# A change to a kernel

A Trainium2 kernel in raw Bass. Each change is traced through the code before it is run; then its result is given, and at the end why.

## The inputs

From the reference program:

~~~python
kernel_name = 'mk_flamingo_gated_d2_seqx_r4_39e561'
~~~

The reference program's inputs, by name, type and shape:

~~~text
x: float32 [16, 112, 512]
ctx_2048: float32 [16, 375, 512]
g_xattn: float32 [2]
g_ffn: float32 [2]
L0_ffn_SU_ug: float32 [512]
L0_ffn_SU_dp: float32 [2048]
L0_ffn_Wscale_ug: float32 [4096]
L0_ffn_Wscale_dp: float32 [512]
L0_ffn_W_up: float32 [2048, 512]
L0_ffn_W_gate: float32 [2048, 512]
L0_ffn_W_down: float32 [512, 2048]
L1_xattn_Wq: float32 [512, 2048]
L1_xattn_Wk: float32 [512, 512]
L1_xattn_Wv: float32 [512, 512]
L1_xattn_Wo: float32 [2048, 512]
L1_xattn_q_norm_w: float32 [128]
L1_xattn_k_norm_w: float32 [128]
L1_ffn_Wa: float32 [512, 1536]
L1_ffn_Wp: float32 [512, 512]
L1_ffn_w_std: float32 [16]
L1_ffn_w_rec: float32 [16]
~~~

## The kernel

This version passes the check below. Parts that the changes do not touch are left out, as marked.

~~~python
from contextlib import ExitStack
import concourse.bass as bass
from concourse import mybir
F32 = mybir.dt.float32
F32R = mybir.dt.float32r
U8 = mybir.dt.uint8
ALU = mybir.AluOpType
ACT = mybir.ActivationFunctionType
AX = mybir.AxisListType
B, S, T, D = 16, 112, 375, 512
P = 128
DC = D // P
H = 16
HD = D // H
G = 4
HPG = H // G
KC, KP = 3, P
TP = KC * KP
TAIL = T - (KC - 1) * KP
TE = T + 1
# ... lines 21 to 26 left out
PASSES = ((0, 0), (0, 1), (1, 0))
# ... lines 28 to 46 left out
    def sem(self, name):
        self.semaphores.append(self.nc.alloc_semaphore(f"{self.phase}_{name}"))
        return self.semaphores[-1]
# ... lines 50 to 57 left out
    last = count // 2 - 1
    body((count - 2, 0, last), (count - 1, 1, last), None)
    body((count - 1, 1, last), None, None)
def constants(m):
    return {
# ... lines 63 to 67 left out
        "later": m.sb("later", [S, S], U8),
# ... lines 69 to 76 left out
RAW = 2
# ... lines 78 to 102 left out
def phase_a(nc, keep, io, ab):
    PAIRS = H // 2
# ... lines 105 to 107 left out
    RING, PT_RING, HALVES = 3, 3, G // 2
# ... lines 109 to 111 left out
    with Memory(nc, "a") as m:
# ... lines 113 to 121 left out
        probs = m.sb("probs", [S, RING, 2, TP])
# ... lines 123 to 129 left out
        nmax = m.sb("nmax", [S, 2, H])
        sums = m.sb("sums", [S, 2, H])
# ... lines 132 to 144 left out
        ones, later = m.sb("ones", [P, P]), m.sb("later", [S, S])
        score = m.ps("score", [P, HPG, 512])
# ... lines 147 to 171 left out
        scores_ready, masked, max_done, probs_ready = sems("scores_ready", "masked", "max_done", "probs_ready")
# ... lines 173 to 204 left out
        def halves(buffer, h):
            both = buffer.rearrange("p (a two n) -> p a two n", two=2, n=h)
            return both[:, :, 0, :], both[:, :, 1, :]
        def rows(n):
            return slice(HD * n, HD * n + HD)
        @block.sync
        def _(sp):
            def load_ctx(b):
                whole = io["ctx"][b, 0:T - TAIL, :].rearrange("(c p) d -> p c d", p=KP)
                tail = io["ctx"][b, T - TAIL:T, :]
                if b == 0:
# ... lines 216 to 218 left out
                    for part in (slice(0, S), slice(S, TAIL)):
# ... lines 220 to 226 left out
                for part in (slice(0, S), slice(S, TAIL)):
# ... lines 228 to 237 left out
            def load_weights(n):
                src = io["Wv" if n else "Wk"].rearrange("(c p) n -> p c n", p=P)
                for h in range(2):
                    chunks = slice(2 * h, 2 * h + 2)
# ... lines 242 to 256 left out
            def store_job(b, n):
# ... lines 258 to 263 left out
                elif kind == "rotate":
# ... lines 265 to 280 left out
            with nc.allow_non_contiguous_dma(reason="a few words"):
                for n, name in enumerate(("q_norm_w", "k_norm_w")):
                    sp.dma_start(qw[:, n:n + 1], io[name].rearrange("(p a) -> p a", a=1)).then_inc(qw_loaded, 16)
                for n, name in enumerate(("g_xattn", "g_ffn")):
                    row = io[name].rearrange("(a n) -> a n", a=1)
                    sp.dma_start(gate_raw[:, 2 * n:2 * n + 2], row.broadcast_to([P, 2])).then_inc(gates_loaded, 16)
# ... lines 287 to 290 left out
            sp.dma_start(signs[:, :], io["SU_ug"].rearrange("(a n) -> a n", a=1).broadcast_to([S, D])).then_inc(signs_loaded, 16)
# ... lines 292 to 294 left out
            sp.dma_start(ab["down_scale"][:, :], row.broadcast_to([P, D])).then_inc(ab["scales_loaded"], 16)
# ... lines 296 to 342 left out
        def _(pool):
# ... lines 344 to 351 left out
            pool.affine_select(out=later[:, :], in_=ones[0:S, 0:S], compare_op=ALU.is_gt, fill=0.0,
# ... lines 353 to 377 left out
            def rotate_output(b):
# ... lines 379 to 382 left out
                for stage in range(2):
                    (first, second), (sums_, differences) = halves(z[:, stage, :], P << stage), halves(z[:, 1 - stage, :], P << stage)
# ... lines 385 to 387 left out
            def rotate_down(b, n):
# ... lines 389 to 393 left out
                (first, second), out = halves(down[:, stage % 2, :], P << stage), halves(down[:, 1 - stage % 2, :], P << stage)[part]
# ... lines 395 to 420 left out
        def _(act):
            def weights_hi(n):
                for h in range(2):
                    chunks = slice(2 * h, 2 * h + 2)
# ... lines 425 to 434 left out
            def exps(b, n):
                t = PAIRS * b + n
                act.wait_ge(max_done, t + 1)
                if t >= RING:
                    act.wait_ge(turned_ready, 2 * (t - RING) + 2)
                for i in range(2):
                    h = 2 * n + i
                    last = act.activation(probs[:, t % RING, i, 0:T], score[0:S, h % HPG, 0:T], ACT.Exp, bias=nmax[:, b % 2, h:h + 1],
                                          accum_out=sums[:, b % 2, h:h + 1])
                last.then_inc(probs_ready, 1)
            def probs_copy(b, n):
                act.wait_ge(turned_ready, 2 * (PAIRS * b + n) + 1)
                k, half = divmod(PAIRS * b + n, 2)
                act.activation(pT[:, k % PT_RING, :, 2 * half, :], turned[0:KP, 0:KC * S].rearrange("p (c s) -> p c s", c=KC),
# ... lines 449 to 505 left out
            for b in range(B + 1):
                cur, before, after = b < B, 0 < b <= B, b + 1 < B
                for n in range(PAIRS):
# ... lines 509 to 531 left out
                    elif after:
# ... lines 533 to 562 left out
        def _(dve):
            dve.sem_inc(kn_done, 1)
            dve.memset(ctx[96:P, 0, KC - 1, :], 0.0).then_inc(padded, 1)
            dve.memset(score[0:S, :, 512 - S:512], -10000.0).then_inc(lowest_set, 1)
            dve.memset(ctx[96:P, 1:CTX, KC - 1, :], 0.0).then_inc(padded, 1)
            dve.memset(probs[:, :, :, T:TP], 0.0).then_inc(probs_padded, 1)
            dve.wait_ge(lowest_set, 1)
            def weights_lo(n, h):
                dve.wait_ge(w_hi, 2 * n + h + 1)
                chunks, cols = slice(2 * h, 2 * h + 2), slice(n * D, (n + 1) * D)
                dve.tensor_tensor(w[1][:, chunks, cols], w_raw[:, n, chunks, :], f32(w[0][:, chunks, cols]), ALU.subtract).then_inc(w_split, 1)
# ... lines 574 to 578 left out
            def ctx_lo(b, c):
                dve.wait_ge(kT_hi, KC * b + c + 1)
                src = ctx_bank(b, c)[:, 0:DC * KP].rearrange("p (c k) -> p c k", c=DC)
                cols = slice(c * KP, (c + 1) * KP)
                dve.tensor_tensor(kT[1][:, b % 2, :, cols], src, f32(kT[0][:, b % 2, :, cols]), ALU.subtract).then_inc(kT_split, 1)
# ... lines 584 to 587 left out
            def maximum(b, n):
                t = PAIRS * b + n + 1
                pair = slice(2 * n % HPG, 2 * n % HPG + 2)
                dve.wait_ge(scores_ready, (t + 1) // 2)
                dve.copy_predicated(score[0:S, pair, T - S:T], keep["later"][:, :].unsqueeze(1).broadcast_to([S, 2, S]),
                                    score[0:S, pair, 512 - S:512]).then_inc(masked, 1)
                dve.wait_ge(masked, t)
                dve.tensor_reduce(nmax[:, b % 2, 2 * n:2 * n + 2], score[0:S, pair, 0:T], axis=AX.X, op=ALU.max, negate=True).then_inc(max_done, 1)
            def probs_copy(b, n):
                dve.wait_ge(turned_ready, 2 * (PAIRS * b + n) + 2)
                k, half = divmod(PAIRS * b + n, 2)
                dve.tensor_copy(pT[:, k % PT_RING, :, 2 * half + 1, :], turned[0:KP, 0:KC * S].rearrange("p (c s) -> p c s", c=KC)).then_inc(pT_second, 1)
            def sum_keys(b, c):
                dve.wait_ge(squared, KC * b + c + 1)
                dve.tensor_reduce(ssq[:, :], squares[:, :].rearrange("p (g d) -> p g d", g=G), axis=AX.X, op=ALU.add).then_inc(ssq_done, 1)
            def scale_keys(b, c):
                dve.wait_ge(rk_done, KC * b + c + 1)
                dve.wait_ge(kt_turned, KC * b + c + 1)
                dve.tensor_tensor(kn[:, :].rearrange("p (g d) -> p g d", g=G), keys[0:KP, :].rearrange("p (g d) -> p g d", g=G),
                                  rk[:, :].unsqueeze(2).broadcast_to([KP, G, P]), ALU.mult).then_inc(kn_done, 1)
            def reciprocals(b):
                dve.wait_ge(probs_ready, PAIRS * b + PAIRS)
                dve.reciprocal(rsum[:, :], sums[:, b % 2, :]).then_inc(rsum_done, 1)
# ... lines 611 to 613 left out
            def gated(b):
# ... lines 615 to 618 left out
                dve.tensor_tensor(tmp[:, :].rearrange("p (h d) -> p h d", h=H), outp[0:S, :].rearrange("p (h d) -> p h d", h=H),
                                  rgate[:, :].unsqueeze(2).broadcast_to([S, H, HD]), ALU.mult).then_inc(tmp_done, 1)
# ... lines 621 to 642 left out
            def hadamard(stage):
# ... lines 644 to 650 left out
                (first, second), (sums_, differences) = halves(source, 1 << stage), halves(target, 1 << stage)
# ... lines 652 to 658 left out
            dve.tensor_copy(keep["later"][:, :], later[:, :]).then_inc(later_set, 1)
# ... lines 660 to 673 left out
            for b in range(B + 1):
                cur, before, after = b < B, 0 < b <= B, b + 1 < B
                for n in range(PAIRS):
# ... lines 677 to 684 left out
                    if n % 2 == 0:
                        if cur and n + 2 < PAIRS:
                            maximum(b, n + 2)
                        elif after:
# ... lines 689 to 711 left out
                    if n % 2 == 0:
                        if cur and n + 3 < PAIRS:
                            maximum(b, n + 3)
                        elif after:
# ... lines 716 to 733 left out
        def _(pe):
# ... lines 735 to 737 left out
            def free_out(*use):
# ... lines 739 to 744 left out
                elif kind == "keys":
                    pe.wait_ge(k_out, KC * b + i + 1)
                elif kind == "back":
                    pe.wait_ge(tmp_done, b + 1)
                elif kind == "job":
# ... lines 750 to 752 left out
                elif kind == "ctx":
                    pe.wait_ge(kT_split, KC * b + i + 1)
                elif kind == "queries":
# ... lines 756 to 780 left out
            def scores(b, g):
                if b == 0 and g == 0:
                    pe.wait_ge(lowest_set, 1)
                else:
                    pe.wait_ge(probs_ready, PAIRS * b + 2 * g)
                if g == 0:
                    pe.wait_ge(q_split, b + 1)
                    pe.wait_ge(kT_split, KC * b + KC)
                for m, (s, r) in enumerate(PASSES):
                    for j in range(HPG):
                        last = pe.matmul(score[0:S, j, 0:TE], qT[s][rows(j), b % 2, g, :], kT[r][rows(j), b % 2, g, 0:TE],
                                         start=m == 0, stop=m == len(PASSES) - 1)
                last.then_inc(scores_ready, 1)
            def project(b, what, c, first, end):
                bank, ready = (keys, k_ready) if what == "k" else (values, v_ready)
                cols = slice(0, D) if what == "k" else slice(D, 2 * D)
                if first == 0:
# ... lines 798 to 803 left out
                    elif c < 2 and b + 1 < B:
                        pe.wait_ge(kT_split, KC * (b + 1) + 2 * c + 1)
                    elif b or c:
                        pe.wait_ge(v_out, KC * b + c)
                passes = [(s, r, k) for s, r in PASSES for k in range(DC)]
# ... lines 809 to 811 left out
                for n, (s, r, k) in enumerate(passes):
                    if first <= n < end:
# ... lines 814 to 817 left out
                        last = pe.matmul(bank[0:KP, :], kT[s][:, b % 2, k, c * KP:(c + 1) * KP], w[r][:, k, cols],
# ... lines 819 to 827 left out
            def turn_probs(b, n, i):
                t = PAIRS * b + n
                if i == 0:
                    pe.wait_ge(probs_ready, t + 1)
# ... lines 832 to 837 left out
                for c in range(KC):
                    last = pe.transpose(turned[0:KP, c * S:(c + 1) * S], probs[:, t % RING, i, c * KP:(c + 1) * KP], ident[0:S, 0:S])
                last.then_inc(turned_ready, 1)
            def weigh(b, m):
# ... lines 842 to 844 left out
                for i in range(2):
                    g = 2 * m + i
                    for c in range(KC):
                        for j in range(HPG):
                            h = HPG * g + j
                            last = pe.matmul(outp[rows(j), i * S:(i + 1) * S], ctx[:, b % CTX, c, h * HD:(h + 1) * HD],
# ... lines 851 to 858 left out
            def run_job(b, n):
# ... lines 860 to 866 left out
                elif kind == "down":
# ... lines 868 to 894 left out
            scores(0, 0)
            project(0, "k", 0, 0, 6)
            for b in range(B + 1):
                cur, before, after = b < B, 0 < b <= B, b + 1 < B
                for n in range(PAIRS):
                    if n % 2 == 0:
                        if cur and n + 2 < PAIRS:
                            scores(b, n // 2 + 1)
                        elif after:
                            scores(b + 1, 0)
# ... lines 905 to 970 left out
def phase_b(nc, keep, io, ab, bq):
# ... lines 972 to 990 left out
    with Memory(nc, "b") as m:
# ... lines 992 to 1003 left out
        head_raw, head_clip, head_scale, half = (
# ... lines 1005 to 1041 left out
        def _(sp):
# ... lines 1043 to 1045 left out
            def load_turned(g):
# ... lines 1047 to 1049 left out
                cols = slice(P * first_tile[g], P * first_tile[g + 1])
                for n in range(2):
                    sp.dma_start(f32(turned(n, g)[:, :, 0:TILES[g] * P]), io["xt"][n, :, :, cols]).then_inc(xt_loaded[g], 16)
# ... lines 1053 to 1083 left out
            for n, name in enumerate(("w_std", "w_rec")):
                with nc.allow_non_contiguous_dma(reason="a few words"):
                    sp.dma_start(head_raw[:, n, :], io[name].rearrange("(a n) -> a n", a=1).broadcast_to([P, H])).then_inc(head_loaded, 16)
# ... lines 1087 to 1093 left out
            def load_next():
# ... lines 1095 to 1100 left out
                for n in range(G):
                    cols = slice(n * D, (n + 1) * D)
                    sp.dma_start(next_w[:, :, cols], io["Wq"].rearrange("(c p) n -> p c n", p=P)[:, :, cols]).then_inc(bq["wq_loaded"][n], 16)
# ... lines 1104 to 1112 left out
        def _(pool):
# ... lines 1114 to 1137 left out
            pool.memset(half, 0.5).then_inc(halved, 1)
            pool.wait_ge(halved, 1)
            pool.wait_ge(clipped, 1)
            pool.tensor_tensor(head_scale, head_clip, half, ALU.pow).then_inc(head_scaled, 1)
# ... lines 1142 to 1186 left out
        def _(dve):
# ... lines 1188 to 1191 left out
            def clip_scales():
                dve.wait_ge(head_loaded, 32)
                dve.tensor_scalar(head_clip, head_raw, CLIP, None, ALU.max).then_inc(clipped, 1)
                dve.tensor_scalar(swap[:, :, :], head_raw[:, 1, :].unsqueeze(2).broadcast_to([P, H, R]), THRESHOLD, None, ALU.is_gt).then_inc(swapped, 1)
            def columns(n, width):
                return wa[:, n * D:(n + 1) * D].rearrange("p (h d) -> p h d", h=H)[:, :, width]
            def order_weights(c):
                dve.wait_ge(head_scaled, 1)
                dve.wait_ge(wa_loaded, 16 * c + 16)
                for n, first in enumerate((QL, KL)):
                    dve.tensor_tensor(low[:, n, :, :], wa_raw[:, first:first + H * R].rearrange("p (h r) -> p h r", h=H),
                                      head_scale[:, 1, :].unsqueeze(2).broadcast_to([P, H, R]), ALU.mult).then_inc(low_done, 1)
                if c:
                    dve.wait_ge(wa_stored, 16 * c)
                for n, first in enumerate((QS, KS)):
                    dve.tensor_tensor(columns(n, slice(0, DS)), wa_raw[:, first:first + H * DS].rearrange("p (h d) -> p h d", h=H),
                                      head_scale[:, 0, :].unsqueeze(2).broadcast_to([P, H, DS]), ALU.mult).then_inc(wa_scaled, 1)
                dve.wait_ge(low_done, 2 * c + 2)
                for n in range(2):
                    dve.tensor_copy(columns(n, slice(DS, HD)), low[:, n, :, :]).then_inc(wa_placed, 1)
# ... lines 1212 to 1214 left out
                for n in range(2):
                    dve.copy_predicated(columns(n, slice(DS, HD)), swap[:, :, :], low[:, 1 - n, :, :]).then_inc(wa_done, 1)
# ... lines 1217 to 1272 left out
        def _(pe):
            def project(t):
# ... lines 1275 to 1281 left out
                for n, out in ((1, gate[p]), (0, up[p])):
                    if t == LATE + 2 and n == 0:
                        pe.wait_ge(xr_split, 1)
                    for k, (s, r) in enumerate(PASSES):
                        for d in range(DC):
                            last = pe.matmul(out[:, 0:width], wu[s][:, p, n, d, :], turned(r, g)[:, d, 0:width],
                                             start=k == 0 and d == 0, stop=k == len(PASSES) - 1 and d == DC - 1)
                last.then_inc(gu_ready, 1)
            def reduce(t):
# ... lines 1291 to 1297 left out
                for b in range(TILES[g]):
                    for k, (s, r) in enumerate(PASSES):
                        last = pe.matmul(y[b][:, :], hT[s][:, p, b * P:(b + 1) * P], wd[r][:, p, :],
                                         start=c == 0 and k == 0, stop=c == IC - 1 and k == len(PASSES) - 1)
# ... lines 1302 to 1326 left out
def phase_c_queries(nc, keep, io, wo, bq, qd):
    TILES = B * S // P
    LAG = 2
# ... lines 1330 to 1332 left out
    with Memory(nc, "q") as m:
# ... lines 1334 to 1363 left out
        def _(sp):
            def load_x(b, p, half):
# ... lines 1366 to 1368 left out
            def body(before, cur, after):
# ... lines 1370 to 1387 left out
                if before:
                    b, p, half = before
# ... lines 1390 to 1393 left out
        def _(pool):
            def deviations(b, p, half):
# ... lines 1396 to 1410 left out
        def _(act):
# ... lines 1412 to 1416 left out
            def head(cur):
                b, p, half = cur
                act.wait_ge(x_turned, b + 1)
                act.activation(xT[0][:, p, :, :], x_bank[:, 0:DC * P].rearrange("p (c s) -> p c s", c=DC), ACT.Copy).then_inc(x_hi, 1)
            def copy_queries(b, p, half, n):
                t = G * b + n + 1
                act.wait_ge(q_turned, t + 2)
                act.wait_ge(q_stored[p], 16 * half + 16)
                act.activation(qT[:, p, G * n:G * n + G, :], t_bank[n % 2][:, 0:G * P].rearrange("p (h s) -> p h s", h=G),
                               ACT.Copy).then_inc(q_copied, 1)
            def body(before, cur, after):
                for n in range(G):
# ... lines 1429 to 1434 left out
                    if n == (SPLIT_WO if cur else 0) and before:
                        h, p, half = before
                        act.wait_ge(wo_loaded[p], 16 * half + 16)
# ... lines 1438 to 1448 left out
        def _(dve):
# ... lines 1450 to 1456 left out
            def moments(b, p, half):
                dve.wait_ge(x_loaded[p], 16 * half + 16)
# ... lines 1459 to 1465 left out
            def normalize(b, p, half):
# ... lines 1467 to 1469 left out
            def x_lo(b, p, half):
# ... lines 1471 to 1478 left out
            def sum_squares(b, n):
                t = G * b + n + 1
                dve.wait_ge(squared, t)
                dve.tensor_reduce(ssq[:, n % 2, :], squares[:, :].rearrange("p (h d) -> p h d", h=G), axis=AX.X, op=ALU.add).then_inc(ssq_done, 1)
            def scale(b, n):
# ... lines 1484 to 1486 left out
                dve.tensor_tensor(qn[:, n % 2, :].rearrange("p (h d) -> p h d", h=G), q_bank[n][:, :].rearrange("p (h d) -> p h d", h=G),
                                  rq[:, n % 2, :].unsqueeze(2).broadcast_to([P, G, XHD]), ALU.mult).then_inc(qn_done, 1)
# ... lines 1489 to 1511 left out
        def _(pe):
# ... lines 1513 to 1521 left out
            def project(b, p, n):
# ... lines 1523 to 1525 left out
                for k, (s, r) in enumerate(PASSES):
                    for c in range(DC):
                        last = pe.matmul(q_bank[n][:, :], xT[s][:, p, c, :], weights(r, n)[:, c, :],
                                         start=k == 0 and c == 0, stop=k == len(PASSES) - 1 and c == DC - 1)
# ... lines 1530 to 1549 left out
def phase_c_attention(nc, keep, io, wo, qd, cd):
    HEADS = B * H
    GROUPS = B * G
    SLOTS = HEADS // 2
    AHEAD, RING = 4, 4
    LAG = 6
# ... lines 1556 to 1558 left out
    def tile_at(s):
        first = G
        for i, n in enumerate(SPREAD):
# ... lines 1562 to 1566 left out
    def pieces(b):
        first = b * S % TOKENS
        n = min(S, TOKENS - first)
        return [(slice(0, n), slice(first, first + n))] + ([(slice(n, S), slice(0, S - n))] if n < S else [])
    def finished(u):
        i, heads = tile_at((u - LAG) // 2)
        return i if u % 2 == 0 and i is not None and heads[-1] == H - 1 else None
    with Memory(nc, "c") as m:
        q_raw, k_raw, v_raw = qd["q_raw"], qd["k_raw"], qd["v_raw"]
        q, k = ([m.sb(f"{name}_{n}", shape, F32R) for n in ("hi", "lo")] for name, shape in (("q", [P, RING, HPG, P]), ("k", [P, RING, KC * P])))
        q, k = [part[:, :, :, 0:S] for part in q], [part[:, :, 0:TE] for part in k]
        v = [m.sb(f"v_{n}", [KP, RING, KC, P], F32R) for n in ("hi", "lo")]
# ... lines 1579 to 1583 left out
        probs = qd["probs"]
        nmax, sums, rsum = (m.sb(n, [S, 2 * H]) for n in ("nmax", "sums", "rsum"))
        m.sb("room", [P, 56])
        oT = [m.sb(f"oT_{n}", [P, H, TOKENS], F32R) for n in ("hi", "lo")]
        score = [m.ps(f"score{n}", [P, 512]) for n in range(AHEAD)]
# ... lines 1589 to 1595 left out
        scores_ready, max_done, probs_ready, rsum_done, scaled = (m.sem(n) for n in ("scores_ready", "max_done", "probs_ready", "rsum_done", "scaled"))
# ... lines 1597 to 1603 left out
        def _(sp):
# ... lines 1605 to 1631 left out
            def load_next():
# ... lines 1633 to 1635 left out
                for n, name in enumerate(WEIGHTS[0:3]):
# ... lines 1637 to 1642 left out
            for t in range(RAW, GROUPS + 9):
# ... lines 1644 to 1648 left out
                if i is not None:
# ... lines 1650 to 1653 left out
        def _(pool):
            def scale(n):
                pool.wait_ge(rsum_done, n + 1)
                pool.tensor_tensor(probs[:, n % AHEAD, 0:T], probs[:, n % AHEAD, 0:T], rsum[:, n % (2 * H):n % (2 * H) + 1].broadcast_to([S, T]),
                                   ALU.mult).then_inc(scaled, 1)
            def values_lo(t):
                pool.wait_ge(v_hi, t + 1)
                pool.tensor_tensor(v[1][:, t % RING, :, :], v_raw[:, t % RAW, :, :], f32(v[0][:, t % RING, :, :]), ALU.subtract).then_inc(v_split, 1)
# ... lines 1662 to 1666 left out
            def queries_lo(t):
                pool.wait_ge(q_hi, t + 1)
                pool.tensor_tensor(q[1][:, t % RING, :, :], q_raw[:, t % RAW, :, :], f32(q[0][:, t % RING, :, :]), ALU.subtract).then_inc(q_split, 1)
            def keys_lo(t):
                pool.wait_ge(k_hi, t + 1)
                pool.tensor_tensor(k[1][:, t % RING, :], k_raw[:, t % RAW, :], f32(k[0][:, t % RING, :]), ALU.subtract).then_inc(k_split, 1)
# ... lines 1673 to 1677 left out
            for u in range(SLOTS + 12):
# ... lines 1679 to 1689 left out
                if i is not None and i < TILES - 1:
                    deviations(i)
        @block.scalar
        def _(act):
            def queries_hi(t):
                act.wait_ge(q_loaded[t % RAW], 16 * (t // RAW) + 16)
                if t >= RING:
                    act.wait_ge(scores_ready, HPG * (t - RING) + HPG)
                act.activation(q[0][:, t % RING, :, :], q_raw[:, t % RAW, :, :], ACT.Copy).then_inc(q_hi, 1)
            def keys_hi(t):
                act.wait_ge(k_loaded[t % RAW], 16 * (t // RAW) + 16)
                if t >= RING:
                    act.wait_ge(scores_ready, HPG * (t - RING) + HPG)
                act.activation(k[0][:, t % RING, :], k_raw[:, t % RAW, :], ACT.Copy).then_inc(k_hi, 1)
            def values_hi(t):
                act.wait_ge(v_loaded[t % RAW], 16 * (t // RAW) + 16)
                if t >= RING:
                    act.wait_ge(out_ready, t - RING + 1)
                act.activation(v[0][:, t % RING, :, :], v_raw[:, t % RAW, :, :], ACT.Copy).then_inc(v_hi, 1)
            def exps(n):
                act.wait_ge(max_done, n + 1)
# ... lines 1711 to 1713 left out
                act.activation(probs[:, n % AHEAD, 0:T], score[n % AHEAD][0:S, 0:T], ACT.Exp, bias=nmax[:, c:c + 1],
                               accum_out=sums[:, c:c + 1]).then_inc(probs_ready, 1)
# ... lines 1716 to 1722 left out
            def out_hi(t):
# ... lines 1724 to 1732 left out
                for tokens, place in pieces(b):
                    last = act.activation(oT[0][:, HPG * g:HPG * g + HPG, place], src[:, :, tokens], ACT.Copy)
# ... lines 1735 to 1743 left out
            for u in range(SLOTS + 3):
# ... lines 1745 to 1760 left out
        def _(dve):
            def keys_lo(t):
                dve.wait_ge(k_hi, t + 1)
                dve.tensor_tensor(k[1][:, t % RING, :], k_raw[:, t % RAW, :], f32(k[0][:, t % RING, :]), ALU.subtract).then_inc(k_split, 1)
            def maximum(n):
                c = n % (2 * H)
                dve.wait_ge(scores_ready, n + 1)
                dve.tensor_reduce(nmax[:, c:c + 1], score[n % AHEAD][0:S, 0:T], axis=AX.X, op=ALU.max, negate=True).then_inc(max_done, 1)
            def reciprocals(n):
                c = n % (2 * H)
                dve.wait_ge(probs_ready, n + 2)
                dve.reciprocal(rsum[:, c:c + 2], sums[:, c:c + 2]).then_inc(rsum_done, 2)
# ... lines 1773 to 1777 left out
            def out_lo(t):
# ... lines 1779 to 1781 left out
                for tokens, place in pieces(b):
                    heads = slice(HPG * g, HPG * g + HPG)
                    last = dve.tensor_tensor(oT[1][:, heads, place], src[:, :, tokens], f32(oT[0][:, heads, place]), ALU.subtract)
# ... lines 1785 to 1803 left out
            dve.memset(probs[:, :, T:TP], 0.0).then_inc(probs_padded, 1)
# ... lines 1805 to 1810 left out
            for u in range(SLOTS + 12):
# ... lines 1812 to 1818 left out
                if u % 2 == 0 and 4 <= u < SLOTS + 3:
                    out_lo((u - 4) // 2)
                i = finished(u - 1)
                if i is not None:
                    finish(i)
                i = finished(u - 3)
                if i is not None and i < TILES - 1:
                    moments(i)
                i = finished(u - 7)
                if i is not None and i < TILES - 1:
                    normalize(i)
        @block.tensor
        def _(pe):
            ident = keep["ident"]
            def scores(n):
                t, j = divmod(n, HPG)
                if j == 0:
                    pe.wait_ge(q_split, t + 1)
                    pe.wait_ge(k_split, t + 1)
                if n >= AHEAD:
                    pe.wait_ge(probs_ready, n - AHEAD + 1)
                for i, (s, r) in enumerate(PASSES):
                    last = pe.matmul(score[n % AHEAD][0:S, 0:TE], q[s][:, t % RING, j, :], k[r][:, t % RING, :],
                                     start=i == 0, stop=i == len(PASSES) - 1)
                last.then_inc(scores_ready, 1)
            def turn(n):
# ... lines 1845 to 1849 left out
                for c in range(KC):
                    last = pe.transpose(turned[n % 2][0:KP, c * S:(c + 1) * S], probs[:, n % AHEAD, c * KP:(c + 1) * KP], ident[0:S, 0:S])
                last.then_inc(turned_ready, 1)
            def weigh(t):
# ... lines 1854 to 1857 left out
                for n, (s, r) in enumerate(PASSES):
                    for c in range(KC):
                        last = pe.matmul(outp[:, 0:HPG * S], v[s][:, t % RING, c, :], pT[r][:, t % 2, c, :, :].rearrange("p j s -> p (j s)"),
                                         start=n == 0 and c == 0, stop=n == len(PASSES) - 1 and c == KC - 1)
                last.then_inc(out_ready, 1)
            def project(s):
                i, heads = tile_at(s)
                for h in heads:
                    place = slice(i * P % TOKENS, i * P % TOKENS + P)
# ... lines 1867 to 1870 left out
                    for n, (s, r) in enumerate(PASSES):
                        last = pe.matmul(y[:, :], oT[s][:, h, place], wo[r][:, h, :], start=h == 0 and n == 0,
                                         stop=h == H - 1 and n == len(PASSES) - 1)
                    last.then_inc(projected, 1)
            for n in range(AHEAD):
                scores(n)
            for u in range(SLOTS + 5):
# ... lines 1878 to 1880 left out
                for n in (2 * u + AHEAD, 2 * u + AHEAD + 1):
                    if n < HEADS:
                        scores(n)
                if u % 2 and 3 <= u < SLOTS + 3:
# ... lines 1885 to 1887 left out
def phase_d(nc, keep, io, qd, cd):
    RING, V_RING = 4, 5
    QUADS = B * G
    SLOTS = QUADS // 2
    SPAN = SLOTS // NG
    V0 = 2 * H * DS
    LOWEST = -3.4028234663852886e38
    SPARE = 256
    scale = float(HD) ** -0.5
    weights = WEIGHTS
    FIRST_BLOCKS = "x0 x1 x2 x3 q0 k0 q1 k1 q2 k2 q3 k3"
    SCORES_AFTER = "q2"
    START = {0: "v0 v1", 1: "v2 v3"}
    SECOND_TURNED = {0: "x0 x1", 1: "x2 x3"}
    TURNED = {-2: "x0", -1: "x1", 0: "x2", 1: "x3"}
    LATER = {2: "q0", 3: "k0 q1", 4: "k1", 5: "q2 k2", 6: "q3", 7: "k3 v0", 8: "v1", 9: "v2 v3"}
# ... lines 1904 to 1909 stand in the diff
            found += [(g, name) for name in (LAST if g == NG - 1 else LATER).get(u - SPAN * (g - 1), "").split()]
        return found
    def turns(u):
        return [(g, name) for g in range(1, NG) for name in (SECOND_TURNED if g == 1 else TURNED).get(u - SPAN * (g - 1), "").split()]
    def weighed(u):
        return [b for b in range(B) if u == 2 * b + 2]
    def finished(u):
        return [b for b in range(B) if u == 2 * b + 2 + (b >= LATE)]
    first_blocks = [(0, name) for name in FIRST_BLOCKS.split()]
    order = first_blocks + [item for u in range(SLOTS) for item in blocks(u) + turns(u)]
    uses = first_blocks + [use for u in range(SLOTS + 2) for use in blocks(u) + [(b, "y") for b in finished(u)] + turns(u)]
    FIRST = len(first_blocks)
# ... lines 1922 to 1925 left out
    def rows(j):
        return slice(HD * j, HD * j + HD)
    with Memory(nc, "f") as m:
# ... lines 1929 to 1938 left out
        probs = m.sb("probs", [S, RING, HPG, S])
        nmax = m.sb("nmax", [S, 2, 2 * HPG])
        sums, rsum = (m.sb(n, [S, RING, HPG]) for n in ("sums", "rsum"))
        pT = m.sb("pT", [S, 2, HPG, S])
        oT = [m.sb(f"oT_{n}", [P, DC, S], F32R) for n in ("hi", "lo")]
        xin, xout = cd["xnorm"][0:S, :, :], cd["xout"][0:S, :, :]
        last_tile = B * S // P - 1
        tile_out, tile_norm = cd["xout"][:, last_tile % 2, :], cd["xnorm"][:, last_tile % 2, :]
        stats = m.sb("stats", [P, 16])
        x_bn, x_mv, x_ve, x_rstd = stats[:, 0:6], stats[:, 6:8], stats[:, 8:9], stats[:, 9:10]
        x_counted, x_moments, x_shifted, x_scaled, n_done = (m.sem(n) for n in ("x_counted", "x_moments", "x_shifted", "x_scaled", "n_done"))
        score = m.ps("score", [P, HPG, 512])
        work = [m.ps(f"work{n}", [P, 512]) for n in range(2)]
        turned, outp = (m.ps(n, [P, 512]) for n in ("turned", "outp"))
        w_loaded = qd["w_loaded"]
        w_hi, w_split, wp_hi, wp_split = (m.sem(n) for n in ("w_hi", "w_split", "wp_hi", "wp_split"))
        xn_loaded = qd["xn_loaded"]
# ... lines 1956 to 1962 stand in the diff
        def bank(g, name):
            n = uses.index((g, name))
            return (*work, turned, outp)[n % 4] if n < FIRST else work[n % 2]
        def weight_of(name):
            n = int(name[1]) + (G if name[0] == "k" else 0)
# ... lines 1968 to 1975 stand in the diff
                if b >= BPG:
                    sp.wait_ge(work_ready, number(b // BPG - 1, "x3"))
                sp.dma_start(xn[b % BPG], io["xn3"][b, :, :]).then_inc(xn_loaded[b % BPG], 16)
            def load_weight(name):
                if name == "v":
                    sp.dma_start(wide_raw[:, :, :], io["Wa"].rearrange("(c p) n -> p c n", p=P)[:, :, V0:V0 + D]).then_inc(w_loaded[name], 16)
                elif name == "p":
                    sp.wait_ge(w_split, weights.index("v") + 1)
                    sp.dma_start(wide_raw[:, :, :], io["Wp"].rearrange("(c p) n -> p c n", p=P)).then_inc(w_loaded[name], 16)
                else:
                    if int(name[1]) >= 2:
                        sp.wait_ge(w_split, weights.index(name[0] + str(int(name[1]) - 2)) + 1)
# ... lines 1988 to 2019 left out
        def _(pool):
            for t in range(QUADS):
                r = t % RING
                pool.wait_ge(rsum_done, t + 1)
                pool.tensor_tensor(probs[:, r, :, :], probs[:, r, :, :], rsum[:, r, :].unsqueeze(2).broadcast_to([S, HPG, S]),
# ... lines 2025 to 2031 left out
        def _(act):
            def output_weights_hi(n):
                act.wait_ge(w_loaded["p"], 16)
                part = slice(n * DC // WP_PARTS, (n + 1) * DC // WP_PARTS)
# ... lines 2036 to 2038 left out
                if name == "v":
                    act.activation(w[0][:, :, 2 * D:], wide_raw[:, :, :], ACT.Copy).then_inc(w_hi, 1)
                else:
                    act.activation(w[0][:, :, weight_of(name)], raw_of(name), ACT.Copy).then_inc(w_hi, 1)
            def item_hi(g, name):
                src, n = bank(g, name), int(name[1])
                act.wait_ge(work_ready, number(g, name))
                if name[0] == "x":
                    act.activation(xT[0][:, g % 2, n, :], src[:, 0:GS], ACT.Copy).then_inc(work_hi, 1)
                elif name[0] == "q":
                    act.activation(q[0][:, g % 2, n, :], src[:, 0:GS], ACT.Copy, scale=scale).then_inc(work_hi, 1)
                elif name[0] == "k":
                    act.activation(k[0][:, g % 2, n, :], src[:, 0:GS], ACT.Copy).then_inc(work_hi, 1)
# ... lines 2052 to 2063 stand in the diff
                if b:
                    act.wait_ge(y_ready, b)
                act.activation(oT[0][:, :, :], outp[:, 0:DC * S].rearrange("p (c s) -> p c s", c=DC), ACT.Copy).then_inc(o_hi, 1)
            weights_hi("q0")
            for name in ("x0", "x1", "x2", "x3"):
                item_hi(0, name)
            weights_hi("k0")
            item_hi(0, "q0")
            weights_hi("q1")
            item_hi(0, "k0")
            weights_hi("k1")
            item_hi(0, "q1")
            weights_hi("q2")
# ... lines 2077 to 2087 left out
            for u in range(SLOTS + 2):
# ... lines 2089 to 2092 left out
                if u + 1 < SLOTS:
# ... lines 2094 to 2100 left out
        def _(dve):
            dve.memset(score[0:S, :, SPARE:SPARE + S], LOWEST).then_inc(lowest_set, 1)
            dve.wait_ge(lowest_set, 1)
            def output_weights_lo(n):
                dve.wait_ge(wp_hi, n + 1)
                part = slice(n * DC // WP_PARTS, (n + 1) * DC // WP_PARTS)
# ... lines 2107 to 2111 left out
                else:
                    dve.tensor_tensor(w[1][:, :, weight_of(name)], raw_of(name), f32(w[0][:, :, weight_of(name)]), ALU.subtract).then_inc(w_split, 1)
            def item_lo(g, name):
                if name[0] == "v":
                    return
                src, n = bank(g, name), int(name[1])
                dve.wait_ge(work_hi, number(g, name))
                if name[0] == "x":
                    dve.tensor_tensor(xT[1][:, g % 2, n, :], src[:, 0:GS], f32(xT[0][:, g % 2, n, :]), ALU.subtract).then_inc(work_lo, 1)
                elif name[0] == "q":
                    dve.scalar_tensor_tensor(out=q[1][:, g % 2, n, :], in0=src[:, 0:GS], scalar=scale, in1=f32(q[0][:, g % 2, n, :]),
                                             op0=ALU.mult, op1=ALU.subtract).then_inc(work_lo, 1)
                elif name[0] == "k":
# ... lines 2125 to 2135 stand in the diff
                dve.reciprocal(rsum[:, t % RING, :], sums[:, t % RING, :]).then_inc(rsum_done, 1)
            def probs_copy(t):
                dve.wait_ge(turned_ready, t + 1)
                dve.tensor_copy(pT[:, t % 2, :, :], turned[0:S, 0:HPG * S].rearrange("p (j s) -> p j s", j=HPG)).then_inc(pT_copied, 1)
            def out_lo(b):
                dve.wait_ge(o_hi, b + 1)
                dve.tensor_tensor(oT[1][:, :, :], outp[:, 0:DC * S].rearrange("p (c s) -> p c s", c=DC), f32(oT[0][:, :, :]),
                                  ALU.subtract).then_inc(o_split, 1)
            def finish(b):
                p = b % 2
                dve.wait_ge(y_ready, b + 1)
                dve.wait_ge(xin_loaded[p], 16 * (b // 2) + 16)
                if b >= 2:
                    dve.wait_ge(x_stored[p], 16 * (b // 2))
                dve.scalar_tensor_tensor(out=xout[:, p, :], in0=bank(b, "y")[0:S, :], scalar=keep["gates"][0:S, 3:4], in1=xin[:, p, :],
# ... lines 2151 to 2166 left out
            item_lo(0, "k2")
            weights_lo("k3")
            reciprocal(0)
            item_lo(0, "q3")
            reciprocal(1)
            item_lo(0, "k3")
            weights_lo("v")
            dve.bn_stats(x_bn[:, :], tile_out).then_inc(x_counted, 1)
            dve.wait_ge(x_counted, 1)
            dve.bn_aggr(x_mv[:, :], x_bn[:, :]).then_inc(x_moments, 1)
            for u in range(SLOTS + 3):
                for b in finished(u - 1):
# ... lines 2179 to 2188 stand in the diff
                    reciprocal(2 * u + 2)
                for g, name in blocks(u)[:1]:
                    item_lo(g, name)
                if u < SLOTS:
                    probs_copy(2 * u + 1)
                if u + 1 < SLOTS:
                    reciprocal(2 * u + 3)
                if u < WP_PARTS:
                    output_weights_lo(u)
                if u == 0:
                    dve.wait_ge(x_scaled, 1)
                    dve.tensor_scalar(tile_norm, tile_out, x_mv[:, 0:1], x_rstd[:, 0:1], ALU.subtract, ALU.mult).then_inc(n_done, 1)
        @block.tensor
        def _(pe):
            ident = keep["ident"]
            def free_bank(g, name):
                n = uses.index((g, name))
                used = n - 4 if n < FIRST else n - 2
                if n in (FIRST, FIRST + 1):
                    used = max(u for u in range(FIRST) if bank(*uses[u]) is work[n % 2])
# ... lines 2209 to 2215 left out
            def run_item(g, name):
                out, n = bank(g, name), int(name[1])
# ... lines 2218 to 2222 left out
                    last.then_inc(work_ready, 1)
                    return
                pe.wait_ge(work_hi, number(g, "x3"))
                if g == 0:
                    pe.wait_ge(w_split, weights.index("v" if name[0] == "v" else name) + 1)
                for m_, (s, r) in enumerate(PASSES):
                    if m_ == 1:
                        pe.wait_ge(work_lo, split_number(g, "x3"))
                    for c in range(DC):
                        flags = dict(start=m_ == 0 and c == 0, stop=m_ == len(PASSES) - 1 and c == DC - 1)
                        if name[0] == "v":
                            last = pe.matmul(out[0:S, :], xT[s][:, g % 2, c, n * S:(n + 1) * S], w[r][:, c, 2 * D:], **flags)
# ... lines 2235 to 2255 stand in the diff
                    pe.wait_ge(pT_copied, t)
                else:
                    pe.wait_ge(work_lo, split_number(0, "q3"))
                for j in range(HPG):
                    last = pe.transpose(turned[0:S, j * S:(j + 1) * S], probs[:, t % RING, j, :], ident[0:S, 0:S])
                last.then_inc(turned_ready, 1)
            def weigh(t):
                b, i = divmod(t, G)
                g, j = divmod(b, BPG)
                pe.wait_ge(pT_copied, t + 1)
                if t == 0:
                    pe.wait_ge(work_lo, split_number(0, "k3"))
# ... lines 2268 to 2271 left out
                for n in range(HPG):
                    h = HPG * i + n
                    last = pe.matmul(outp[rows(n), i * S:(i + 1) * S], v[:, b % V_RING, h * HD:(h + 1) * HD], pT[:, t % 2, n, :],
                                     start=True, stop=True)
                if i == G - 1:
                    last.then_inc(out_ready, 1)
            def project(b):
                pe.wait_ge(o_split, b + 1)
                free_bank(b, "y")
                if b == 0:
                    pe.wait_ge(wp_split, WP_PARTS)
                for n, (s, r) in enumerate(PASSES):
                    for c in range(DC):
                        last = pe.matmul(bank(b, "y")[0:S, :], oT[s][:, c, :], wp[r][:, c, :], start=n == 0 and c == 0,
# ... lines 2286 to 2293 stand in the diff
                    next_scores(0)
            for u in range(SLOTS + 2):
                if u + 1 < SLOTS:
                    next_scores(u + 1)
                if 0 < u <= SLOTS:
                    weigh(2 * u - 2)
                    weigh(2 * u - 1)
                if u < SLOTS:
                    turn(2 * u)
                for g, name in blocks(u)[:1]:
                    run_item(g, name)
                for b in finished(u):
                    if not blocks(u):
                        project(b)
                if u < SLOTS:
# ... lines 2309 to 2316 left out
def flamingo_layers(nc, ins, out):
# ... lines 2318 to 2328 left out
    with Memory(nc, "keep") as m:
        keep = constants(m)
# ... lines 2331 to 2341 left out
        with Memory(nc, "qd", side="right") as shared:
            shared.sb("room", [P, 56])
            raws, rows = (shared.sb(name, [P, n]) for name, n in (("raws", RAW * (HPG * S + TE + KC * P)), ("rows", 3 * D)))
            qd = {
# ... lines 2346 to 2349 left out
                "squares": rows[:, 0:D],
                "qn": rows[:, D:3 * D].rearrange("p (n d) -> p n d", n=2),
                "probs": rows[0:S, 0:4 * TP].rearrange("p (n t) -> p n t", n=4),
                "xn": [rows[0:S, j * D:(j + 1) * D] for j in range(3)] + [raws[0:S, 3 * D:4 * D]],
# ... lines 2354 to 2390 left out
~~~

## The check

Each version is built for the chip and then run in the instruction-level simulator with its race detector on. The run must end, and the outputs must be finite and agree with the reference within bounds. A version can fail by a data race, a semaphore race, a deadlock, NaN or inf, wrong values, a read of memory that it has not written, or a refusal by the build. The simulator fills memory that was never written with NaN and refuses most reads of bytes that still belong to an earlier tile.

## Change 1, to the kernel above

~~~diff
--- before.py
+++ after.py
@@ -1904,6 +1904,7 @@
     LAST = {2: "q0", 3: "k0 q1", 4: "k1", 5: "q2 k2", 6: "q3", 7: "k3", 8: "v0", 10: "v1", 12: "v2", 14: "v3"}
     LATE = 11
     WP_PARTS = 2
+    PAIRED = 50
     def blocks(u):
         found = [(0, name) for name in START.get(u, "").split()]
         for g in range(1, NG):
@@ -1956,7 +1957,7 @@
         xin_loaded = [m.sem(f"xin_loaded{p}") for p in range(2)]
         x_stored = [m.sem(f"x_stored{p}") for p in range(2)]
         work_ready, work_hi, work_lo, lowest_set = (m.sem(n) for n in ("work_ready", "work_hi", "work_lo", "lowest_set"))
-        scores_ready, masked, max_done, probs_ready = (m.sem(n) for n in ("scores_ready", "masked", "max_done", "probs_ready"))
+        first_pair, scores_ready, masked, max_done, probs_ready = (m.sem(n) for n in ("first_pair", "scores_ready", "masked", "max_done", "probs_ready"))
         rsum_done, scaled, turned_ready, pT_copied = (m.sem(n) for n in ("rsum_done", "scaled", "turned_ready", "pT_copied"))
         out_ready, o_hi, o_split, y_ready, x_done = (m.sem(n) for n in ("out_ready", "o_hi", "o_split", "y_ready", "x_done"))
         block = m.block()
@@ -1968,8 +1969,16 @@
             return slice(n * P, (n + 1) * P)
         def raw_of(name):
             return raw[2 * (int(name[1]) % 2) + (name[0] == "k")]
-        def columns_of(t):
-            return slice(t % 2 * S, t % 2 * S + S)
+        def place_of(t, j):
+            if t < PAIRED:
+                return j, slice(t % 2 * S, t % 2 * S + S)
+            return 2 * (t % 2) + j % 2, slice(j // 2 * S, j // 2 * S + S)
+        def nmax_of(t, j):
+            if t < PAIRED:
+                return 2 * j + t % 2
+            return HPG * (t % 2) + 2 * (j % 2) + j // 2
+        def together(t):
+            return t - t % 2 + 2 if t < PAIRED else t + 1
         @block.sync
         def _(sp):
             def load_normal(b):
@@ -2052,12 +2061,14 @@
                 else:
                     act.activation(v[:, (BPG * g + n) % V_RING, :], src[0:S, :], ACT.Copy).then_inc(work_hi, 1)
             def exps(t):
-                act.wait_ge(max_done, t // 2 + 1)
+                act.wait_ge(max_done, together(t))
                 if t >= RING:
                     act.wait_ge(turned_ready, t - RING + 1)
                 for j in range(HPG):
-                    last = act.activation(probs[:, t % RING, j, :], score[0:S, j, columns_of(t)], ACT.Exp,
-                                          bias=nmax[:, t // 2 % 2, 2 * j + t % 2:2 * j + t % 2 + 1], accum_out=sums[:, t % RING, j:j + 1])
+                    bank, cols = place_of(t, j)
+                    n = nmax_of(t, j)
+                    last = act.activation(probs[:, t % RING, j, :], score[0:S, bank, cols], ACT.Exp,
+                                          bias=nmax[:, t // 2 % 2, n:n + 1], accum_out=sums[:, t % RING, j:j + 1])
                 last.then_inc(probs_ready, 1)
             def out_hi(b):
                 act.wait_ge(out_ready, b + 1)
@@ -2125,11 +2136,20 @@
                     dve.tensor_tensor(k[1][:, g % 2, n, :], src[:, 0:GS], f32(k[0][:, g % 2, n, :]), ALU.subtract).then_inc(work_lo, 1)
             def maximum(u):
                 eight = score[0:S, :, 0:2 * S].rearrange("p j (n s) -> p j n s", n=2)
-                dve.wait_ge(scores_ready, u + 1)
+                dve.wait_ge(scores_ready, 2 * u + 2)
                 dve.copy_predicated(eight, keep["later"][:, :].unsqueeze(1).unsqueeze(1).broadcast_to([S, HPG, 2, S]),
-                                    score[0:S, :, SPARE:SPARE + S].unsqueeze(2).broadcast_to([S, HPG, 2, S])).then_inc(masked, 1)
-                dve.wait_ge(masked, u + 1)
+                                    score[0:S, :, SPARE:SPARE + S].unsqueeze(2).broadcast_to([S, HPG, 2, S])).then_inc(masked, 2)
+                dve.wait_ge(masked, 2 * u + 2)
                 dve.tensor_reduce(nmax[:, u % 2, :].rearrange("p (j n) -> p j n", j=HPG), eight, axis=AX.X, op=ALU.max,
+                                  negate=True).then_inc(max_done, 2)
+            def quad_maximum(t):
+                own, u = slice(2 * (t % 2), 2 * (t % 2) + 2), t // 2
+                four = score[0:S, own, 0:2 * S].rearrange("p a (n s) -> p a n s", n=2)
+                dve.wait_ge(scores_ready, t + 1)
+                dve.copy_predicated(four, keep["later"][:, :].unsqueeze(1).unsqueeze(1).broadcast_to([S, 2, 2, S]),
+                                    score[0:S, own, SPARE:SPARE + S].unsqueeze(2).broadcast_to([S, 2, 2, S])).then_inc(masked, 1)
+                dve.wait_ge(masked, t + 1)
+                dve.tensor_reduce(nmax[:, u % 2, HPG * (t % 2):HPG * (t % 2) + HPG].rearrange("p (a n) -> p a n", a=2), four, axis=AX.X, op=ALU.max,
                                   negate=True).then_inc(max_done, 1)
             def reciprocal(t):
                 dve.wait_ge(probs_ready, t + 1)
@@ -2179,10 +2199,14 @@
                     finish(b)
                 for g, name in blocks(u - 1)[1:] + turns(u - 1):
                     item_lo(g, name)
-                if u + 1 < SLOTS:
+                if 2 * u + 2 < PAIRED:
                     maximum(u + 1)
+                elif u + 1 < SLOTS:
+                    quad_maximum(2 * u + 2)
                 if u < SLOTS:
                     probs_copy(2 * u)
+                if PAIRED <= 2 * u + 2 and u + 1 < SLOTS:
+                    quad_maximum(2 * u + 3)
                 for b in weighed(u):
                     out_lo(b)
                 if u + 1 < SLOTS:
@@ -2235,21 +2259,29 @@
                         else:
                             last = pe.matmul(out[:, 0:GS], w[s][:, c, weight_of(name)], xT[r][:, g % 2, c, :], **flags)
                 last.then_inc(work_ready, 1)
-            def scores(t):
+            def scores(t, half=None):
                 b, i = divmod(t, G)
                 g, j = divmod(b, BPG)
                 if t == 0:
                     pe.wait_ge(lowest_set, 1)
-                if t >= 2:
-                    pe.wait_ge(probs_ready, t - t % 2)
+                if half == 1:
+                    pe.wait_ge(first_pair, t - PAIRED + 1)
+                elif t >= 2:
+                    pe.wait_ge(probs_ready, t - t % 2 if t < PAIRED + 2 else t - 1)
                 pe.wait_ge(work_lo, max(split_number(g, f"q{i}"), split_number(g, f"k{i}")))
                 tokens = slice(j * S, (j + 1) * S)
+                heads = range(HPG) if half is None else range(2 * half, 2 * half + 2)
                 for n, (s, r) in enumerate(PASSES):
-                    for h in range(HPG):
-                        last = pe.matmul(score[0:S, h, columns_of(t)], q[s][rows(h), g % 2, i, tokens], k[r][rows(h), g % 2, i, tokens],
+                    for h in heads:
+                        bank, cols = place_of(t, h)
+                        last = pe.matmul(score[0:S, bank, cols], q[s][rows(h), g % 2, i, tokens], k[r][rows(h), g % 2, i, tokens],
                                          start=n == 0, stop=n == len(PASSES) - 1)
-                if t % 2:
+                if half == 0:
+                    last.then_inc(first_pair, 1)
+                elif half == 1:
                     last.then_inc(scores_ready, 1)
+                elif t % 2:
+                    last.then_inc(scores_ready, 2)
             def turn(t):
                 pe.wait_ge(scaled, t + 1)
                 if t:
@@ -2286,8 +2318,13 @@
                                          stop=n == len(PASSES) - 1 and c == DC - 1)
                 last.then_inc(y_ready, 1)
             def next_scores(u):
-                for t in (2 * u, 2 * u + 1):
-                    scores(t)
+                if 2 * u < PAIRED:
+                    for t in (2 * u, 2 * u + 1):
+                        scores(t)
+                else:
+                    for half in range(2):
+                        for t in (2 * u, 2 * u + 1):
+                            scores(t, half)
             for g, name in first_blocks:
                 run_item(g, name)
                 if name == SCORES_AFTER:
~~~

### Trace

1. The diff, hunk by hunk.
 - `PAIRED = 50`: a constant for quads t = 0..63 (QUADS = 64, SLOTS = 32).
 - `first_pair`: one new semaphore.
 - `columns_of` gives way to `place_of` (score bank and columns), `nmax_of` (index in 8) and `together` (a `max_done` value).
 - `exps`: a new wait value, a new score slice and a new bias column.
 - `maximum`: now counts in twos on `scores_ready`, `masked` and `max_done`. `quad_maximum(t)` is new: two banks, counts of one.
 - DVE loop: from t = 50 the maximum splits into two calls around `probs_copy(2 * u)`.
 - `scores(t, half)`: heads 0,1 or 2,3; new waits and increments.
 - `next_scores`: from slot 25, order is half 0 of both quads, then half 1 of both.

2. Placement. For t < 50, head j is in bank j, columns 0..111 or 112..223, as before. For t = 50, `2 * (t % 2) + j % 2` puts heads 0,2 in bank 0 and 1,3 in bank 1, with heads 2,3 at columns 112..223. For t = 51 the same holds in banks 2 and 3. All columns end at 224, below `SPARE` = 256, and 256 + 112 = 368 fits in 512. The `LOWEST` memset covers that range in all four banks, so `score[0:S, own, SPARE:SPARE + S]` is always written before it is read.

3. Do two row tiles now write one bank together? `rows(h)` starts at 32h, so heads 0 and 2 are different row tiles in bank 0, and the Trainium skill's PSUM page states that this collides unless software orders it. PE order in slot 25: half 0 of 50 (banks 0,1), half 0 of 51 (banks 2,3), half 1 of 50 (banks 0,1), half 1 of 51. Half 1 waits `pe.wait_ge(first_pair, t - PAIRED + 1)`: 1 for t = 50, 2 for t = 51. The increment sits on the last matmul of half 0, and matmuls finish in program order, so head 0's write has landed before head 2's starts. Half 0 of 51 may overlap half 1 of 50, but in other banks. Within a half, the two heads have separate banks. The last value is 14 for t = 63, after 14 increments; the counter only grows by one per quad, so no other increment can meet a wait early.

4. Does half 1's `start` spoil half 0's sum? On the quadrants that it writes, a start clears the bits of the whole bank, not its data. Half 0's three passes, with `stop` on the last, all precede half 1 on PE. No group is open then, so columns 0..111 keep their values. Half 1's own passes accumulate in columns 112..223 with its own bits.

5. Are the banks free when refilled? t = 50 waits `probs_ready` 50 (`t - t % 2`), and t = 51 < 52 also waits 50: exps 0..49 are done, which releases all four banks, including the other head's row tile there. t = 52 waits 51: exps(50), the last reader of banks 0,1, is done, and it could only run after half 1 of 50. t = 53 waits 52, i.e. exps(51) on banks 2,3. t = 63 waits 62. Half 1 skips this wait, yet its own half 0 met it earlier on the same queue.

6. Counters. `scores_ready`: odd t < 50 adds 2, giving 50 after t = 49; `maximum(24)` waits 50. Then one per quad: t = 50 gives 51, and `quad_maximum(50)` waits 51. `masked` and `max_done` run the same way: pair u waits 2u + 2 after an increment of 2; t = 50 waits 51. `together(48)` = `together(49)` = 50, `together(50)` = 51, `together(63)` = 64. The total is 25·2 + 14 = 64. Increments of 2 also occur in phase c on `rsum_done`.

7. DVE loop. u = 23 runs `maximum(24)`. u = 24 has 2u + 2 = 50, so `quad_maximum(50)`, `probs_copy(48)`, `quad_maximum(51)`. u = 30 runs 62 and 63; u = 31 runs neither. Each quad is covered once, in counter order. Dropping `u + 1 < SLOTS` from the first branch is harmless, since it implies u ≤ 23. The initial `maximum(0)` call lies in left-out lines.

8. Engine conflicts. `quad_maximum(50)` touches banks 0,1 once half 1 of 50 is done, while PE may write banks 2,3. `exps(50)` on banks 0,1 can overlap `quad_maximum(51)` on 2,3. `exps(51)` on 2,3 can overlap half 0 of 52 on 0,1. No bank is shared by two engines at once. The reduce follows the masking through `dve.wait_ge(masked, t + 1)`.

9. `nmax` layout. The reduce writes [S, 2, 2] at offset 4·(t % 2), indexed a·2 + n, with a = bank in the pair and n = column half. Head j has a = j % 2, n = j // 2, so the index is `HPG * (t % 2) + 2 * (j % 2) + j // 2`: a match (t = 51, j = 2 gives 5 on both sides). Before t = 50, 2j + t % 2 equals the old index. Overwriting: t = 52 reuses half u % 2 = 0, last read by exps(48) and exps(49), which `probs_ready` 51, through PE and `scores_ready`, covers.

10. Operands. `four` is [S, 2, 2, S] of score; the mask stays the U8 SBUF tile with two broadcast dims, the data stays the only PSUM tensor input. Local `bank` in `exps` and `scores` hides the function `bank`, but neither body calls it.

11. Does the delayed `quad_maximum(2u + 3)` close a cycle? It stands behind `probs_copy(2u)`, which needs PE `turn(2u)`. On PE that follows `next_scores(u + 1)` and weigh(2u-2), weigh(2u-1). `next_scores(u + 1)` needs at most exps(2u+1), whose maximum was in DVE slot u - 1. The weighs need `probs_copy` up to 2u - 1, and `turn(2u)` needs `scaled` 2u + 1 from `reciprocal(2u)`, all DVE slot u - 1. So turn(2u) does not depend on exps(2u+3). `reciprocal(2u + 2)` needs only exps(2u+2), whose maximum comes first; `reciprocal(2u + 3)` comes after the second maximum. The ACT loop lines are left out, so its interleaving is not traced; the printed waits show no back edge.

12. Weighing. No fault is found in the printed lines. The riskiest access is head 2 or 3 writing a bank that head 0 or 1 just wrote from another row tile; `pe.wait_ge(first_pair, t - PAIRED + 1)` closes it. What remains uncertain is the hidden ACT ordering and any hidden user of the recounted semaphores. The forecast is that the version passes.

Verdict before the run: it passes the check (chance of passing: 88 in 100).

### Result

The version passed the check. It also gave the right result on a Trainium2 chip.

## Why change 1 passed

A near version failed with a data race:

~~~text
PsumBankConflict: PSUM bank conflict (core 0): PE WRITE(f_score) and the earlier PE WRITE(f_score) both use PSUM bank 0, partitions 0-31, and nothing orders them: the earlier instruction is PE instruction #11936 and engine PE is only synchronized with PE instructions through #11915. PSUM collision: two Tensor Engine matmuls from different row tiles (stationary operands at SBUF partitions 0 and 64, tiling mode 32x128) write the same PSUM bank quadrant (partitions 0-111 and 0-111) without ordering. The PE array runs different row tiles of one tiling mode concurrently; on trn2 this is NRT error 1004 (PSUM_COLLISION) at 4 or more fp32 columns per matmul and silently wrong sums at 1-2 columns.
[cut]
~~~

From that version to this one:

~~~diff
--- before.py
+++ after.py
@@ -1958,5 +1958,5 @@
         x_stored = [m.sem(f"x_stored{p}") for p in range(2)]
         work_ready, work_hi, work_lo, lowest_set = (m.sem(n) for n in ("work_ready", "work_hi", "work_lo", "lowest_set"))
-        scores_ready, masked, max_done, probs_ready = (m.sem(n) for n in ("scores_ready", "masked", "max_done", "probs_ready"))
+        first_pair, scores_ready, masked, max_done, probs_ready = (m.sem(n) for n in ("first_pair", "scores_ready", "masked", "max_done", "probs_ready"))
         rsum_done, scaled, turned_ready, pT_copied = (m.sem(n) for n in ("rsum_done", "scaled", "turned_ready", "pT_copied"))
         out_ready, o_hi, o_split, y_ready, x_done = (m.sem(n) for n in ("out_ready", "o_hi", "o_split", "y_ready", "x_done"))
@@ -2260,21 +2260,24 @@
                             last = pe.matmul(out[:, 0:GS], w[s][:, c, weight_of(name)], xT[r][:, g % 2, c, :], **flags)
                 last.then_inc(work_ready, 1)
-            def scores(t):
+            def scores(t, half=None):
                 b, i = divmod(t, G)
                 g, j = divmod(b, BPG)
                 if t == 0:
                     pe.wait_ge(lowest_set, 1)
-                if t >= 2:
+                if half == 1:
+                    pe.wait_ge(first_pair, t - PAIRED + 1)
+                elif t >= 2:
                     pe.wait_ge(probs_ready, t - t % 2 if t < PAIRED + 2 else t - 1)
                 pe.wait_ge(work_lo, max(split_number(g, f"q{i}"), split_number(g, f"k{i}")))
                 tokens = slice(j * S, (j + 1) * S)
-                halves = (range(HPG),) if t < PAIRED else (range(0, 2), range(2, HPG))
-                for heads in halves:
-                    for n, (s, r) in enumerate(PASSES):
-                        for h in heads:
-                            bank, cols = place_of(t, h)
-                            last = pe.matmul(score[0:S, bank, cols], q[s][rows(h), g % 2, i, tokens], k[r][rows(h), g % 2, i, tokens],
-                                             start=n == 0, stop=n == len(PASSES) - 1)
-                if t >= PAIRED:
+                heads = range(HPG) if half is None else range(2 * half, 2 * half + 2)
+                for n, (s, r) in enumerate(PASSES):
+                    for h in heads:
+                        bank, cols = place_of(t, h)
+                        last = pe.matmul(score[0:S, bank, cols], q[s][rows(h), g % 2, i, tokens], k[r][rows(h), g % 2, i, tokens],
+                                         start=n == 0, stop=n == len(PASSES) - 1)
+                if half == 0:
+                    last.then_inc(first_pair, 1)
+                elif half == 1:
                     last.then_inc(scores_ready, 1)
                 elif t % 2:
@@ -2316,6 +2319,11 @@
                 last.then_inc(y_ready, 1)
             def next_scores(u):
-                for t in (2 * u, 2 * u + 1):
-                    scores(t)
+                if 2 * u < PAIRED:
+                    for t in (2 * u, 2 * u + 1):
+                        scores(t)
+                else:
+                    for half in range(2):
+                        for t in (2 * u, 2 * u + 1):
+                            scores(t, half)
             for g, name in first_blocks:
                 run_item(g, name)
~~~

From `PAIRED` on, `place_of` puts two heads in one bank: at t = 50, heads 0 and 2 share bank 0. `rows(h)` starts them at SBUF partitions 0 and 64, so they are different row tiles.

The rule is in the Trainium skill's PSUM page and in the message: two TensorE writes from different row tiles of one tiling mode into one bank quadrant need ordering. Before t = 50 each bank holds a single head, so the same PE loop met no such pair.

The near version ran `range(0, 2)` and then `range(2, HPG)` inside one `scores(t)` with no wait between them. Its message names `f_score`, bank 0, stationary operands at partitions 0 and 64, and PE #11936 with PE synchronized only through #11915. The pair is likely heads 0 and 2 of t = 50.

Here half 0's last matmul carries `last.then_inc(first_pair, 1)` and half 1 opens with `pe.wait_ge(first_pair, t - PAIRED + 1)`. Values run from 1 at t = 50 to 14 at t = 63. Matmuls complete in program order, so the last one's increment covers the whole half. `next_scores` puts half 0 of both quads first, so the other quad's half, in the other two banks, lies between a half and its partner. Refilling the banks is guarded by `probs_ready` at t - 1 from t = 52 on.

The trace in hindsight. Step 3 decided it: it asked whether row tiles share a bank and closed this with the `first_pair` wait, exactly what the near version lacks. Step 5 closed the reuse across quads.

The 14 increments, the total of 64, `nmax` index 5 for t = 51, j = 2, and the waits 50, 50, 51, 52 and 62 all recount.

Step 11 left the ACT interleaving untraced and step 7 left the first `maximum(0)` call to unprinted lines. The pass shows that neither deadlocks or fails in the simulator, and the separate chip run gave the right result.

To carry over. When a change packs matmuls of one tiling mode whose stationary operands start at different partitions into one PSUM bank quadrant, check that a wait that covers the completion of the earlier matmuls, or an explicit drain of the PE, stands before the later ones, because queue order on the PE does not order different row tiles of one tiling mode.
